# A change to a kernel

A Trainium2 kernel in raw Bass. Each change is traced through the code before it is run; then its result is given, and at the end why.

## The inputs

From the reference program:

~~~python
kernel_name = 'mk_macaron_d1_jaxref_r8_3fba7e'
_drawn_inputs = setup_inputs
def setup_inputs(seed: int=0):
    np.random.seed(seed)
    _w = jnp.asarray
    def _L0_attn_setup():
        import jax, jax.numpy as jnp
        import numpy as np
        H = 16
        W = 64
        NEG = -1000000000.0
        def _neighborhood(t, nb):
            tp = jnp.pad(t, ((0, 0), (W, W), (0, 0), (0, 0)))
            idx = jnp.arange(nb)[:, None] * W + jnp.arange(3 * W)[None, :]
            return tp[:, idx]
        key = jax.random.key(seed)
        k0, k1, k2 = jax.random.split(key, 3)
        B, N, C = (2, 512, 128)
        x = jax.random.normal(k0, (B, N, C), dtype=jnp.float32)
        w_qkv = jax.random.normal(k1, (C, 3 * C), dtype=jnp.float32) * 0.02
        w_out = jax.random.normal(k2, (C, C), dtype=jnp.float32) * 0.02
        b_out = jnp.zeros((C,), dtype=jnp.float32)
        return {'x': x, 'w_qkv': w_qkv, 'w_out': w_out, 'b_out': b_out}
    _L0_attn_in = _L0_attn_setup()
    def _L0_ffn_setup():
        import jax, jax.numpy as jnp
        import numpy as np
        H = 128
        E = 8
        B, S = (4, 256)
        key = jax.random.key(seed)
        k1, k2, k3, k4 = jax.random.split(key, 4)
        x = jax.random.normal(k1, (B, S, H), dtype=jnp.float32)
        wg = jax.random.normal(k2, (H, E), dtype=jnp.float32) * 0.02
        W = jax.random.normal(k3, (E, H, H), dtype=jnp.float32) * 0.02
        b = jax.random.normal(k4, (E, H), dtype=jnp.float32) * 0.02
        return {'x': x, 'wg': wg, 'W': W, 'b': b}
    _L0_ffn_in = _L0_ffn_setup()
    _d = {'L0_attn_x': _L0_attn_in['x'], 'L0_attn_w_qkv': _L0_attn_in['w_qkv'], 'L0_attn_w_out': _L0_attn_in['w_out'], 'L0_attn_b_out': _L0_attn_in['b_out'], 'L0_ffn_wg': _L0_ffn_in['wg'], 'L0_ffn_W': _L0_ffn_in['W'], 'L0_ffn_b': _L0_ffn_in['b']}
    _x0 = _d['L0_attn_x']
    _d['L0_attn_x'] = jax.random.normal(jax.random.fold_in(jax.random.key(seed), 1), (8, 512, 128), dtype=_x0.dtype)
    del _x0
    return _d
def setup_inputs(seed=0):
    import zlib
    import numpy as np
    out = dict(_drawn_inputs(seed))
    spreads = {'L0_attn_b_out': (0.0, 0.1)}
    factors = {'L0_attn_w_qkv': 2.951, 'L0_attn_w_out': 2.901, 'L0_ffn_b': 8.0}
    for name, (base, spread) in spreads.items():
        noise = np.random.default_rng([zlib.crc32(name.encode()), seed]).standard_normal(out[name].shape)
        drawn = base * np.exp(spread * noise) if base else spread * noise
        out[name] = jnp.asarray(drawn.astype(out[name].dtype))
    for name, factor in factors.items():
        out[name] = (out[name] * factor).astype(out[name].dtype)
    return out
~~~

## The kernel

This version passes the check below. Parts that the changes do not touch are left out, as marked.

~~~python
from contextlib import ExitStack
import concourse.bass as bass
from concourse import mybir
F32 = mybir.dt.float32
F16 = mybir.dt.float16
BF16 = mybir.dt.bfloat16
ALU = mybir.AluOpType
ACT = mybir.ActivationFunctionType
AX = mybir.AxisListType
P = 128
NB = 8
SEQ = 512
TILES = SEQ // P
E = 8
CAP = NB * SEQ // E
H = 16
DH = P // H
W = 64
BLOCKS = SEQ // W
HALO = W // 2
KEYS = SEQ + 2 * HALO
G = SEQ // W
C4 = H // 4
TERMS = 3
STACK = 4 * DH * TERMS
SCALE = float(DH) ** -0.5
EPS = 1e-5
NEG = -1.0e9
VW = DH + 1
IDENT = 0
TRI = IDENT + P
ONES = TRI + P
MASKS = ONES + P
HEADS = MASKS + 3 * W
FIRST = HEADS + H
NCONST = FIRST + E
USES = {
    "T": "b_nt a_xt a_gate a_loc b_lg a_gmt a_bias c_ot0 b_pgt b_vg c_ot1 c_ot2 c_ot3 d_xt d_gate d_loc d_gmt d_bias".split(),
    "Y0": "b_q b_v0 c_og0 c_wo0 a_exp0 c_og1 c_wo1 a_exp1 c_og2 c_wo2 c_og3 c_wo3 a_exp2 a_exp3 d_exp0 d_exp1 d_exp2 d_exp3".split(),
    "Y1": "b_k b_v1 c_bt0 a_exp0 c_bt1 a_exp1 c_bt2 c_bt3 a_exp2 a_exp3 d_exp0 d_exp1 d_exp2 d_exp3".split(),
    "O": "c_o0 c_o1 c_o2 b_mt0 c_o3 b_mt1".split(),
    "S0": "c_s0 c_s2 b_s0 b_s1 c_s5 b_s4 b_s5 c_s7".split(),
    "S1": "c_s1 c_s3 c_s4 b_s2 b_s3 c_s6 b_s6 b_s7".split(),
}
def build(nc, x, w_q, w_k, w_v, w_out, b_out, w_gate, w_exp, b_exp, const, out):
    x_v = x.rearrange("b (t p) c -> b p t c", p=P)
    out_v = out.rearrange("b (t p) c -> b p t c", p=P)
    with ExitStack() as ctx:
        def sb(name, shape, dt=F32):
            return ctx.enter_context(nc.sbuf_tensor(name, shape, dt))
        def sem(name):
            return ctx.enter_context(nc.semaphore(name))
        q_dram = nc.dram_tensor("q_parts", (P, TERMS, SEQ), F16).ap()
        k_dram = nc.dram_tensor("k_parts", (P, TERMS, KEYS), F16).ap()
        m_dram = nc.dram_tensor("max_parts", (H, 2, 8, 32), F16).ap()
# ... lines 56 to 66 left out
        onesb = sb("onesb", [P, P], BF16)
        masksb = sb("masksb", [P, 3, W], BF16)
        mhalf = sb("mhalf", [P, TILES])
        x0 = sb("x0", [P, TILES, P])
        x1 = [sb(f"x1_{i}", [P, TILES, P]) for i in range(2)]
        x2 = sb("x2", [P, TILES, P])
        y = sb("y", [P, TILES, P])
# ... lines 74 to 121 left out
        bt = [sb(f"bt{i}", [P, P]) for i in range(2)]
        bank = {n: ctx.enter_context(nc.psum_tensor(f"bank_{n}", [P, 512], F32)) for n in ("T", "Y0", "Y1", "O")}
        for n in ("S0", "S1"):
            bank[n] = ctx.enter_context(nc.psum_tensor(f"bank_{n}", [P, 1024], F32))
        T, Y0, Y1, O = bank["T"], bank["Y0"], bank["Y1"], bank["O"]
        full = {n: sem(f"bank_full_{n}") for n in bank if n != "O"}
        read = {n: sem(f"bank_read_{n}") for n in bank}
        s_bank = {u: n for n in ("S0", "S1") for u in USES[n]}
        per, sems = {}, {}
        def signal(name, count):
            per[name] = count
            sems[name] = sem(name)
# ... lines 134 to 162 left out
        signal("og_ready", TILES)
        signal("y_ready", TILES)
        signal("stored", 16)
        steps = {s: sem(f"dve_steps_{s}") for s in "abcd"}
        LAG = {"a": 0, "b": 1, "c": 2, "d": 2}
        class Round:
            def __init__(self, stages, i, parity):
                self.stages, self.i, self.parity = stages, i, parity
                self.steps = dict.fromkeys("abcd", 0)
                self.claims = dict.fromkeys(USES, 0)
                self.order = {n: [u for u in USES[n] if u[0] in stages] for n in USES}
            def seq(self, stage):
                return self.i - LAG[stage]
            def buf(self, stage):
                return (self.parity + LAG[stage]) % 2
            def position(self, n, use):
# ... lines 179 to 183 left out
            def nth(self, name, k, stage):
                return self.seq(stage) * per[name] + k
            def ran(self, stage, back=1):
                return type(self.i) is not int or self.seq(stage) >= back
            def last(self, name, stage, back=1):
                return (self.seq(stage) - back + 1) * per[name]
            def filled(self, n, use):
                return self.position(n, use) + 1
            def emptied(self, n, use):
                return self.position(n, use) + 2
            def claim(self, n, use):
# ... lines 195 to 200 left out
                self.steps[stage] += 1
                return self.steps[stage]
        def rounds(eng, body):
            body(Round("a", 0, 0))
            body(Round("ab", 1, 1))
            with eng.Fori(0, (NB - 2) // 2) as k:
                body(Round("abcd", 2 * k + 2, 0))
                body(Round("abcd", 2 * k + 3, 1))
            body(Round("bcd", NB, 0))
            body(Round("cd", NB + 1, 1))
        block = ctx.enter_context(nc.Block())
        @block.sync
        def _(sp):
# ... lines 214 to 219 left out
            sp.wait_ge(consts_ready, NCONSTS_READY)
            def sequence(view, i):
                return view[i] if type(i) is int else view[bass.ds(i, 1)].rearrange("b p t c -> p (b t) c")
            def load(r):
                if r.ran("a"):
                    sp.wait_ge(sems["gm_ready0"], r.last("gm_ready0", "a"))
                    sp.nop(nofuse=True)
                if r.ran("a"):
                    sp.wait_ge(sems["x1_ready"], r.last("x1_ready", "a"))
                    sp.nop(nofuse=True)
                sp.dma_start(x0[:, :, :], sequence(x_v, r.seq("a"))).then_inc(sems["x_loaded"], 16)
            def stack(r):
                pb = r.buf("b")
                sp.wait_ge(sems["q_lo_ready"], r.nth("q_lo_ready", 1, "b"))
# ... lines 234 to 246 left out
            def place_max(r):
                for half in range(2):
                    sp.wait_ge(read["O"], r.emptied("O", f"b_mt{half}"))
                    sp.nop(nofuse=True)
                    sp.dma_start(m_dram[:, half, :, :], nmax[:, half, :]).then_inc(sems["max_in_dram"], 16)
# ... lines 252 to 256 left out
            def store(r):
                sp.wait_ge(sems["y_ready"], r.nth("y_ready", TILES, "d"))
                sp.nop(nofuse=True)
                sp.dma_start(sequence(out_v, r.seq("d")), y[:, :, :]).then_inc(sems["stored"], 16)
            def body(r):
                if "a" in r.stages:
                    load(r)
                if "b" in r.stages:
                    stack(r)
# ... lines 266 to 271 left out
            rounds(sp, body)
            sp.wait_ge(sems["stored"], 16 * NB)
        @block.gpsimd
        def _(pool):
            nc.gpsimd.memset(mhalf[:, :], -0.5).then_inc(consts_ready, 1)
            for i in range(2):
                nc.gpsimd.memset(va[i][:, :, :, :], 1.0).then_inc(consts_ready, 1)
            pool.wait_ge(consts_ready, NCONSTS_READY)
            def rsqrt(r, f, stage):
                pool.wait_ge(sems[f"var_ready{f}"], r.nth(f"var_ready{f}", 1, stage))
                nc.gpsimd.tensor_tensor(rstd[f][:, :], ve[f][:, :], mhalf[:, :], ALU.pow).then_inc(sems[f"rstd_ready{f}"], 1)
            def add_bias(r):
                pb = r.buf("b")
                pool.wait_ge(sems["x1_ready"], r.nth("x1_ready", TILES, "b"))
                nc.gpsimd.tensor_tensor(x1b[pb][:, :, :], x1[pb][:, :, :], bout_s[:, :].unsqueeze(1).broadcast_to([P, TILES, P]), ALU.add)\
                    .then_inc(sems["x1b_ready"], 1)
            def global_probs(r):
                pool.wait_ge(sems["kge_ready"], r.nth("kge_ready", 1, "b"))
            def body(r):
                if "b" in r.stages:
                    rsqrt(r, 1, "b")
                if "a" in r.stages:
                    rsqrt(r, 0, "a")
                if "b" in r.stages:
                    add_bias(r)
                if "d" in r.stages:
                    rsqrt(r, 2, "d")
            rounds(pool, body)
        @block.tensor
        def _(pe):
            pe.wait_ge(consts_ready, NCONSTS_READY)
            pe.wait_ge(consts_loaded, 12 * 16)
            def turn(r, f, use, stage):
                pe.wait_ge(read["T"], r.claim("T", use))
                for t in range(TILES):
                    pe.wait_ge(sems[f"xn_ready{f}"], r.nth(f"xn_ready{f}", t + 1, stage))
                    last = nc.tensor.transpose(T[:, t * P:(t + 1) * P], xn[f][:, t, :], ident)
                last.then_inc(full["T"], 1)
            def gate(r, f, stage):
                pe.wait_ge(read["T"], r.emptied("T", stage + "_xt"))
                pe.wait_ge(read["T"], r.claim("T", stage + "_gate"))
                for t in range(TILES):
                    last = nc.tensor.matmul(T[:, t * E:(t + 1) * E], xt[f][:, t * P:(t + 1) * P], wg_s[:, :], start=True, stop=True,
                                            skip_group_check=True)
                last.then_inc(full["T"], 1)
            def locations(r, f, stage):
                pe.wait_ge(sems[f"hot_ready{f}"], r.nth(f"hot_ready{f}", 1, stage))
# ... lines 319 to 328 left out
            def gates_turned(r, f, stage):
                pe.wait_ge(sems[f"gm_ready{f}"], r.nth(f"gm_ready{f}", 1, stage))
                pe.wait_ge(read["T"], r.claim("T", stage + "_gmt"))
                nc.tensor.transpose(T[0:TILES * E, 0:P], gm[f][:, :, :].rearrange("p t e -> p (t e)"), ident).then_inc(full["T"], 1)
            def bias(r, f, stage):
                pe.wait_ge(read["T"], r.emptied("T", stage + "_gmt"))
                pe.wait_ge(read["T"], r.claim("T", stage + "_bias"))
                nc.tensor.matmul(T[:, :], gmt[f][:, :], bexp_s[:, :], start=True, stop=True, skip_group_check=True).then_inc(full["T"], 1)
            def experts(r, f, stage, t):
                for n in range(2):
                    pe.wait_ge(read[f"Y{n}"], r.claim(f"Y{n}", f"{stage}_exp{t}"))
                    nc.tensor.matmul(bank[f"Y{n}"][:, :], xt[f][:, t * P:(t + 1) * P], we_s[:, n * 512:(n + 1) * 512], start=True,
                                     stop=True, skip_group_check=True).then_inc(full[f"Y{n}"], 1)
# ... lines 342 to 347 left out
            def values(r):
                for n in range(2):
                    pe.wait_ge(read[f"Y{n}"], r.claim(f"Y{n}", f"b_v{n}"))
                    for m in range(4):
                        at = (4 * n + m) * W
                        last = nc.tensor.matmul(bank[f"Y{n}"][:, m * P:(m + 1) * P], nt[:, at:at + P], wv_s[:, :], start=True, stop=True,
                                                skip_group_check=True)
                    last.then_inc(full[f"Y{n}"], 1)
            def global_logits(r):
                pe.wait_ge(sems["kge_ready"], r.nth("kge_ready", 1, "b"))
# ... lines 358 to 368 left out
            def global_values(r):
                pe.wait_ge(sems["xgr_ready"], r.nth("xgr_ready", 1, "b"))
                pe.wait_ge(read["T"], r.claim("T", "b_vg"))
                nc.tensor.matmul(T[:, 0:P], xgr[:, :, :].rearrange("p h g -> p (h g)"), wv_s[:, :], start=True, stop=True,
                                 skip_group_check=True).then_inc(full["T"], 1)
# ... lines 374 to 391 left out
            def maxima_turned(r, half):
                s = f"b_s{4 * half + 3}"
                pe.wait_ge(read[s_bank[s]], r.emptied(s_bank[s], s))
                pe.wait_ge(read["O"], r.claim("O", f"b_mt{half}"))
                nc.tensor.transpose(O[:, 0:P], rmax[:, half, :, :, :].rearrange("p h n v -> p (h n v)"), ident).then_inc(sems["max_turned"], 1)
            def weigh(r, n):
                pb = r.buf("c")
                pe.wait_ge(read[s_bank[f"c_s{n}"]], r.emptied(s_bank[f"c_s{n}"], f"c_s{n}"))
                if n % 2 == 0:
                    pe.wait_ge(read["O"], r.claim("O", f"c_o{n // 2}"))
                for h in range(H):
                    j, c = h // 4, h % 4
                    last = nc.tensor.matmul(O[32 * c:32 * c + VW, j * P + (n % 2) * W:j * P + (n % 2 + 1) * W], va[pb][:, n, h, :],
                                            pr[n % 2][:, h, :], start=True, stop=True, skip_group_check=True)
                last.then_inc(sems["weighed"], 1)
            def weighed_turned(r, t):
                pe.wait_ge(read["O"], r.emptied("O", f"c_o{t}"))
                pe.wait_ge(read["T"], r.claim("T", f"c_ot{t}"))
                for j in range(4):
                    last = nc.tensor.transpose(T[:, j * P:(j + 1) * P], osb[t % 2][:, j * P:(j + 1) * P], ident)
                last.then_inc(full["T"], 1)
            def global_out(r, t):
                pe.wait_ge(read["Y0"], r.claim("Y0", f"c_og{t}"))
                pb = r.buf("c")
                nc.tensor.matmul(Y0[:, 0:P], pgt[pb][:, t * P:(t + 1) * P], vge[pb][:, :, :].rearrange("p h d -> p (h d)"), start=True,
                                 stop=True, skip_group_check=True).then_inc(full["Y0"], 1)
            def out_turned(r, t):
                pe.wait_ge(read["Y0"], r.emptied("Y0", f"c_og{t}"))
                pe.wait_ge(read["Y1"], r.claim("Y1", f"c_bt{t}"))
                nc.tensor.transpose(Y1[:, 0:P], og[t % 2][:, :], ident).then_inc(full["Y1"], 1)
            def project(r, t):
                pe.wait_ge(read["Y1"], r.emptied("Y1", f"c_bt{t}"))
                pe.wait_ge(read["Y0"], r.claim("Y0", f"c_wo{t}"))
                nc.tensor.matmul(Y0[:, 0:P], bt[t % 2][:, :], wo_s[:, :], start=True, stop=True, skip_group_check=True)\
                    .then_inc(full["Y0"], 1)
            def body(r):
                a, b, c, d = (s in r.stages for s in "abcd")
                if b:
                    turn(r, 1, "b_nt", "b")
                if a:
                    turn(r, 0, "a_xt", "a")
                if c:
                    logits(r, "c", 0)
                if b:
                    q_k(r)
                if c:
                    logits(r, "c", 1)
                    weigh(r, 0)
                if a:
                    gate(r, 0, "a")
                if b:
                    values(r)
                if c:
                    logits(r, "c", 2)
                    weigh(r, 1)
                if a:
                    locations(r, 0, "a")
                if b:
                    global_logits(r)
                if c:
                    logits(r, "c", 3)
                    weigh(r, 2)
                if a:
                    gates_turned(r, 0, "a")
                    bias(r, 0, "a")
                if c:
                    weighed_turned(r, 0)
                    global_out(r, 0)
                if b:
                    global_turned(r)
                    global_values(r)
                if c:
                    logits(r, "c", 4)
                    out_turned(r, 0)
                    weigh(r, 3)
                    project(r, 0)
                if a:
                    experts(r, 0, "a", 0)
                if b:
                    logits(r, "b", 0)
                if c:
                    weighed_turned(r, 1)
                    global_out(r, 1)
                if b:
                    logits(r, "b", 2)
                if c:
                    weigh(r, 4)
                    out_turned(r, 1)
                    project(r, 1)
                if b:
                    logits(r, "b", 1)
                if a:
                    experts(r, 0, "a", 1)
                if c:
                    logits(r, "c", 5)
                if b:
                    logits(r, "b", 3)
                if c:
                    weigh(r, 5)
                    logits(r, "c", 6)
                if b:
                    logits(r, "b", 4)
                if c:
                    weighed_turned(r, 2)
                    global_out(r, 2)
                if b:
                    maxima_turned(r, 0)
                if c:
                    weigh(r, 6)
                    out_turned(r, 2)
                if b:
                    logits(r, "b", 6)
                    logits(r, "b", 5)
                if c:
                    project(r, 2)
                if b:
                    logits(r, "b", 7)
                if c:
                    logits(r, "c", 7)
                    weigh(r, 7)
                    weighed_turned(r, 3)
                    global_out(r, 3)
                    out_turned(r, 3)
                    project(r, 3)
                if a:
                    experts(r, 0, "a", 2)
                if d:
                    turn(r, 2, "d_xt", "d")
                if a:
                    experts(r, 0, "a", 3)
                if d:
                    gate(r, 1, "d")
                    experts(r, 1, "d", 0)
                    locations(r, 1, "d")
                    gates_turned(r, 1, "d")
                    bias(r, 1, "d")
                if b:
                    maxima_turned(r, 1)
                if d:
                    for t in range(1, TILES):
                        experts(r, 1, "d", t)
            rounds(pe, body)
        @block.scalar
        def _(act):
            act.wait_ge(consts_ready, NCONSTS_READY)
            def evacuate(r, n, use, dst, src, scale=1.0):
                act.wait_ge(full[n], r.filled(n, use))
                nc.scalar.activation(dst, src, ACT.Copy, scale=scale).then_inc(read[n], 1)
            def normalise(r, f, stage, src):
                act.wait_ge(sems[f"shift_ready{f}"], r.nth(f"shift_ready{f}", 1, stage))
                for t in range(TILES):
                    nc.scalar.activation(xn[f][:, t, :], src[:, t, :], ACT.Identity, bias=shift[f][:, t:t + 1], scale=rstd[f][:, t:t + 1])\
                        .then_inc(sems[f"xn_ready{f}"], 1)
            def exp(r, n):
                use = f"c_s{n}"
                s = s_bank[use]
                act.wait_ge(full[s], r.filled(s, use))
                if n >= 2:
                    act.wait_ge(sems["weighed"], r.nth("weighed", n - 1, "c"))
                else:
                    if r.ran("c"):
                        act.wait_ge(sems["weighed"], r.last("weighed", "c"))
                nc.scalar.activation(pr[n % 2][:, :, :].rearrange("p h w -> p (h w)"), bank[s][:, :], ACT.Exp).then_inc(read[s], 1)
            def gate_exp(r, f, stage):
                act.wait_ge(read["T"], r.emptied("T", f"{stage}_gate"))
                nc.scalar.activation(lexp[f][:, :, :], lsub[f][:, :, :], ACT.Exp).then_inc(sems[f"lexp_ready{f}"], 1)
# ... lines 558 to 560 left out
            def higher_parts(r):
# ... lines 562 to 566 left out
                nc.scalar.activation(q3[:, 0:3:2, :], qf[:, :].unsqueeze(1).broadcast_to([P, 2, SEQ]), ACT.Copy).then_inc(sems["q_hi_ready"], 1)
                act.wait_ge(read["Y1"], r.emptied("Y1", "b_k"))
                nc.scalar.activation(k3[:, 0:2, HALO:HALO + SEQ], kf[:, :].unsqueeze(1).broadcast_to([P, 2, SEQ]), ACT.Copy)\
                    .then_inc(sems["k_hi_ready"], 1)
            def global_tokens(r):
                act.wait_ge(read["T"], r.emptied("T", "b_nt"))
                nc.scalar.activation(xgr[:, :, :], nt[:, HALO:HALO + SEQ:W].unsqueeze(1).broadcast_to([P, H, G]), ACT.Copy)\
                    .then_inc(sems["xgr_ready"], 1)
            def values(r):
                for n in range(2):
                    evacuate(r, f"Y{n}", f"b_v{n}", va[r.buf("b")][:, 4 * n:4 * n + 4, :, 0:DH],
                             bank[f"Y{n}"][:, :].rearrange("p (n h d) -> p n h d", n=4, h=H))
            def global_exp(r):
                act.wait_ge(read["T"], r.emptied("T", "b_lg"))
                nc.scalar.activation(lge[:, :, :], lgs[:, :, :], ACT.Exp).then_inc(sems["lge_ready"], 1)
            def pair(r, t):
                act.wait_ge(sems["weighed"], r.nth("weighed", 2 * t + 2, "c"))
                nc.scalar.activation(osb[t % 2][:, :], O[:, :], ACT.Copy).then_inc(read["O"], 1)
            def body(r):
                a, b, c, d = (s in r.stages for s in "abcd")
                if b:
                    normalise(r, 1, "b", x1[r.buf("b")])
                    evacuate(r, "T", "b_nt", nt[:, HALO:HALO + SEQ], T[:, :])
                if a:
                    normalise(r, 0, "a", x0)
                    evacuate(r, "T", "a_xt", xt[0][:, :], T[:, :])
                if c:
                    exp(r, 0)
                if b:
                    fp32_qk(r)
                    higher_parts(r)
                if c:
                    exp(r, 1)
                if a:
                    gate_exp(r, 0, "a")
                if b:
                    values(r)
                    global_tokens(r)
                if c:
                    exp(r, 2)
                if b:
                    global_exp(r)
                if c:
                    pair(r, 0)
                    exp(r, 3)
                if a:
                    evacuate(r, "T", "a_gmt", gmt[0][:, :], T[0:TILES * E, 0:P])
                if b:
                    evacuate(r, "T", "b_pgt", pgt[r.buf("b")][:, :], T[:, :])
                if c:
                    exp(r, 4)
                    evacuate(r, "Y1", "c_bt0", bt[0][:, :], Y1[:, 0:P])
                    pair(r, 1)
                    evacuate(r, "Y1", "c_bt1", bt[1][:, :], Y1[:, 0:P])
                    exp(r, 5)
                    exp(r, 6)
                    pair(r, 2)
                    evacuate(r, "Y1", "c_bt2", bt[0][:, :], Y1[:, 0:P])
                    exp(r, 7)
                    pair(r, 3)
                    evacuate(r, "Y1", "c_bt3", bt[1][:, :], Y1[:, 0:P])
                if d:
                    normalise(r, 2, "d", x2)
                    evacuate(r, "T", "d_xt", xt[1][:, :], T[:, :])
                    gate_exp(r, 1, "d")
                    evacuate(r, "T", "d_gmt", gmt[1][:, :], T[0:TILES * E, 0:P])
            rounds(act, body)
        @block.vector
        def _(dve):
# ... lines 636 to 663 left out
            def shifts(r, f, stage):
                dve.wait_ge(sems[f"rstd_ready{f}"], r.nth(f"rstd_ready{f}", 1, stage))
                nc.vector.scalar_tensor_tensor(out=shift[f][:, :], in0=mv[f][:, :, 0], scalar=-1.0, in1=rstd[f][:, :], op0=ALU.mult,
                                               op1=ALU.mult).then_inc(sems[f"shift_ready{f}"], 1)
            def each(ap):
                return ap.unsqueeze(2).broadcast_to([P, TILES, E])
            def route(r, f, stage):
                g = T[:, 0:TILES * E].rearrange("p (t e) -> p t e", e=E)
                dve.wait_ge(full["T"], r.filled("T", f"{stage}_gate"))
                nc.vector.tensor_reduce(lmax[f][:, :], g, AX.X, ALU.max).then_inc(steps[stage], 1)
                dve.wait_ge(steps[stage], r.step(stage, r.mark(stage)))
                nc.vector.tensor_tensor(lsub[f][:, :, :], g, each(lmax[f][:, :]), ALU.subtract).then_inc(read["T"], 1)
# ... lines 676 to 703 left out
            def residual(r, f, stage, src):
                dve.wait_ge(full["T"], r.filled("T", f"{stage}_bias"))
                nc.vector.tensor_tensor(acc[f][:, :, :], T[:, :].rearrange("p (t c) -> p t c", t=TILES), src[:, :, :], ALU.add)\
                    .then_inc(read["T"], 1)
# ... lines 708 to 740 left out
                                        kf[:, ::W].unsqueeze(1).broadcast_to([P, H, G]), ALU.mult).then_inc(sems["kge_ready"], 1)
# ... lines 742 to 749 left out
            def global_probs(r):
                dve.wait_ge(sems["lge_ready"], r.nth("lge_ready", 1, "b"))
                nc.vector.tensor_reduce(lgr[:, :], lge[:, :, :], AX.X, ALU.add).then_inc(steps["b"], 1)
                dve.wait_ge(steps["b"], r.step("b", r.mark("b")))
                nc.vector.reciprocal(lgi[:, :], lgr[:, :]).then_inc(steps["b"], 1)
                dve.wait_ge(steps["b"], r.step("b", r.mark("b")))
                nc.vector.tensor_tensor(pg[:, :, :], lge[:, :, :], all_g(lgi[:, :]), ALU.mult).then_inc(sems["pg_ready"], 1)
            def global_values(r):
                dve.wait_ge(full["T"], r.filled("T", "b_vg"))
                nc.vector.tensor_tensor(vge[r.buf("b")][:, :, :], T[:, 0:P].rearrange("p (h d) -> p h d", d=DH),
                                        heads.unsqueeze(2).broadcast_to([P, H, DH]), ALU.mult).then_inc(read["T"], 1)
            def block_max(r, n):
                use = f"b_s{n}"
                s = s_bank[use]
                dve.wait_ge(full[s], r.filled(s, use))
                nc.vector.tensor_reduce(rmax[:, n // 4, :, n % 4, :], bank[s][:, :].rearrange("p (h v q) -> p h v q", v=2, q=32), AX.X,
                                        ALU.max, apply_transpose=True).then_inc(read[s], 1)
            def query_max(r, half):
                dve.wait_ge(sems["max_turned"], r.nth("max_turned", half + 1, "b"))
                nc.vector.tensor_reduce(nmax[:, half, :], O[:, 0:P].rearrange("p (k q) -> p q k", k=4), AX.X, ALU.max, negate=True)\
                    .then_inc(read["O"], 1)
            def normalise(r, t):
                dve.wait_ge(full["T"], r.filled("T", f"c_ot{t}"))
                o = T[:, :].rearrange("p (h u) -> p h u", u=32)
                nc.vector.reciprocal(rl[t % 2][:, :], o[:, :, DH]).then_inc(steps["c"], 1)
                dve.wait_ge(steps["c"], r.step("c", r.mark("c")))
                nc.vector.tensor_tensor(ol[t % 2][:, :, :], o[:, :, 0:DH], rl[t % 2][:, :].unsqueeze(2).broadcast_to([P, H, DH]), ALU.mult)\
                    .then_inc(read["T"], 1)
                dve.wait_ge(full["Y0"], r.filled("Y0", f"c_og{t}"))
                dve.wait_ge(read["T"], r.emptied("T", f"c_ot{t}"))
                nc.vector.tensor_tensor(og[t % 2][:, :], ol[t % 2][:, :, :].rearrange("p h d -> p (h d)"), Y0[:, 0:P], ALU.add)\
                    .then_inc(read["Y0"], 1)
            def attention_out(r, t):
                dve.wait_ge(full["Y0"], r.filled("Y0", f"c_wo{t}"))
                nc.vector.tensor_tensor(x2[:, t, :], Y0[:, 0:P], x1b[r.buf("c")][:, t, :], ALU.add).then_inc(read["Y0"], 1)
            def body(r):
                a, b, c, d = (s in r.stages for s in "abcd")
                xb, xa = x1[r.buf("b")], x1[r.buf("a")]
                if b:
                    dve.wait_ge(sems["x1_ready"], r.nth("x1_ready", TILES, "b"))
                    statistics(r, 1, "b", xb)
                if a:
                    dve.wait_ge(sems["x_loaded"], r.nth("x_loaded", 16, "a"))
                    statistics(r, 0, "a", x0)
                if b:
                    shifts(r, 1, "b")
                if a:
                    shifts(r, 0, "a")
                if b:
                    lower_parts(r)
                if a:
                    route(r, 0, "a")
                    choose(r, 0, "a")
                if a:
                    keep(r, 0, "a")
                if b:
                    global_shift(r)
                if b:
                    global_probs(r)
                if a:
                    residual(r, 0, "a", x0)
                if c:
                    normalise(r, 0)
                if b:
                    global_values(r)
                if c:
                    attention_out(r, 0)
                if a:
                    combine(r, 0, "a", 0, xa, "x1_ready")
                if b:
                    block_max(r, 0)
                if c:
                    normalise(r, 1)
                    attention_out(r, 1)
                if b:
                    block_max(r, 2)
                    block_max(r, 1)
                if a:
                    combine(r, 0, "a", 1, xa, "x1_ready")
                if b:
                    block_max(r, 3)
                    block_max(r, 4)
                if c:
                    normalise(r, 2)
                if b:
                    query_max(r, 0)
                    block_max(r, 6)
                    block_max(r, 5)
                if c:
                    attention_out(r, 2)
                if b:
                    block_max(r, 7)
                if c:
                    normalise(r, 3)
                    attention_out(r, 3)
                if d:
                    dve.wait_ge(read["Y0"], r.emptied("Y0", "c_wo3"))
                    statistics(r, 2, "d", x2)
                if a:
                    combine(r, 0, "a", 2, xa, "x1_ready")
                if d:
                    shifts(r, 2, "d")
                if a:
                    combine(r, 0, "a", 3, xa, "x1_ready")
                if d:
                    route(r, 1, "d")
                    choose(r, 1, "d")
                    keep(r, 1, "d")
                if d:
                    residual(r, 1, "d", x2)
                if b:
                    query_max(r, 1)
                if d:
                    if r.ran("d"):
                        dve.wait_ge(sems["stored"], r.last("stored", "d"))
                    for t in range(TILES):
                        combine(r, 1, "d", t, y, "y_ready")
                for s, n in DVE_STEPS.items():
                    assert s not in r.stages or r.steps[s] == n, (s, r.steps[s])
            rounds(dve, body)
DVE_STEPS = {"a": 33, "b": 5, "c": 4, "d": 33}
NCONSTS_READY = 3 + 14
def constants(np):
    c = np.zeros((P, NCONST), np.float32)
# ... lines 874 to 884 left out
def kernel(**inputs):
# ... lines 886 to 902 left out
    aps = [nc.dram_tensor(n, v.shape, mybir.dt.from_np(v.dtype), kind="ExternalInput").ap() for n, v in arrays.items()]
    out = nc.dram_tensor("out", (NB, SEQ, P), F32, kind="ExternalOutput").ap()
# ... lines 905 to 908 left out
~~~

## The check

Each version is built for the chip and then run in the instruction-level simulator with its race detector on. The run must end, and the outputs must be finite and agree with the reference within bounds. A version can fail by a data race, a semaphore race, a deadlock, NaN or inf, wrong values, a read of memory that it has not written, or a refusal by the build. The simulator fills memory that was never written with NaN and refuses most reads of bytes that still belong to an earlier tile.

## Change 1, to the kernel above

~~~diff
--- before.py
+++ after.py
@@ -38,9 +38,9 @@
     "T": "b_nt a_xt a_gate a_loc b_lg a_gmt a_bias c_ot0 b_pgt b_vg c_ot1 c_ot2 c_ot3 d_xt d_gate d_loc d_gmt d_bias".split(),
     "Y0": "b_q b_v0 c_og0 c_wo0 a_exp0 c_og1 c_wo1 a_exp1 c_og2 c_wo2 c_og3 c_wo3 a_exp2 a_exp3 d_exp0 d_exp1 d_exp2 d_exp3".split(),
     "Y1": "b_k b_v1 c_bt0 a_exp0 c_bt1 a_exp1 c_bt2 c_bt3 a_exp2 a_exp3 d_exp0 d_exp1 d_exp2 d_exp3".split(),
-    "O": "c_o0 c_o1 c_o2 b_mt0 c_o3 b_mt1".split(),
-    "S0": "c_s0 c_s2 b_s0 b_s1 c_s5 b_s4 b_s5 c_s7".split(),
-    "S1": "c_s1 c_s3 c_s4 b_s2 b_s3 c_s6 b_s6 b_s7".split(),
+    "O": "c_o0 c_o1 c_o2 c_o3 b_mt0 b_mt1".split(),
+    "S0": "c_s0 c_s2 c_s4 c_s6 b_s0 b_s2 b_s4 b_s6".split(),
+    "S1": "c_s1 c_s3 c_s5 c_s7 b_s1 b_s3 b_s5 b_s7".split(),
 }
 def build(nc, x, w_q, w_k, w_v, w_out, b_out, w_gate, w_exp, b_exp, const, out):
     x_v = x.rearrange("b (t p) c -> b p t c", p=P)
@@ -67,7 +67,7 @@
         onesb = sb("onesb", [P, P], BF16)
         masksb = sb("masksb", [P, 3, W], BF16)
         mhalf = sb("mhalf", [P, TILES])
-        x0 = sb("x0", [P, TILES, P])
+        x0 = [sb(f"x0_{i}", [P, TILES, P]) for i in range(2)]
         x1 = [sb(f"x1_{i}", [P, TILES, P]) for i in range(2)]
         x2 = sb("x2", [P, TILES, P])
         y = sb("y", [P, TILES, P])
@@ -163,12 +163,12 @@
         signal("og_ready", TILES)
         signal("y_ready", TILES)
         signal("stored", 16)
-        steps = {s: sem(f"dve_steps_{s}") for s in "abcd"}
-        LAG = {"a": 0, "b": 1, "c": 2, "d": 2}
+        steps = {s: sem(f"dve_steps_{s}") for s in "pabcd"}
+        LAG = {"p": -1, "a": 0, "b": 1, "c": 2, "d": 2}
         class Round:
             def __init__(self, stages, i, parity):
                 self.stages, self.i, self.parity = stages, i, parity
-                self.steps = dict.fromkeys("abcd", 0)
+                self.steps = dict.fromkeys("pabcd", 0)
                 self.claims = dict.fromkeys(USES, 0)
                 self.order = {n: [u for u in USES[n] if u[0] in stages] for n in USES}
             def seq(self, stage):
@@ -201,11 +201,14 @@
                 self.steps[stage] += 1
                 return self.steps[stage]
         def rounds(eng, body):
-            body(Round("a", 0, 0))
-            body(Round("ab", 1, 1))
-            with eng.Fori(0, (NB - 2) // 2) as k:
-                body(Round("abcd", 2 * k + 2, 0))
-                body(Round("abcd", 2 * k + 3, 1))
+            body(Round("p", -1, 1))
+            body(Round("pa", 0, 0))
+            body(Round("pab", 1, 1))
+            body(Round("pabcd", 2, 0))
+            with eng.Fori(0, (NB - 4) // 2) as k:
+                body(Round("pabcd", 2 * k + 3, 1))
+                body(Round("pabcd", 2 * k + 4, 0))
+            body(Round("abcd", NB - 1, 1))
             body(Round("bcd", NB, 0))
             body(Round("cd", NB + 1, 1))
         block = ctx.enter_context(nc.Block())
@@ -221,13 +224,13 @@
             def sequence(view, i):
                 return view[i] if type(i) is int else view[bass.ds(i, 1)].rearrange("b p t c -> p (b t) c")
             def load(r):
-                if r.ran("a"):
-                    sp.wait_ge(sems["gm_ready0"], r.last("gm_ready0", "a"))
+                if r.ran("p"):
+                    sp.wait_ge(sems["var_ready0"], r.last("var_ready0", "p"))
                     sp.nop(nofuse=True)
-                if r.ran("a"):
-                    sp.wait_ge(sems["x1_ready"], r.last("x1_ready", "a"))
+                if r.ran("p", 2):
+                    sp.wait_ge(sems["x1_ready"], r.last("x1_ready", "p", 2))
                     sp.nop(nofuse=True)
-                sp.dma_start(x0[:, :, :], sequence(x_v, r.seq("a"))).then_inc(sems["x_loaded"], 16)
+                sp.dma_start(x0[r.buf("p")][:, :, :], sequence(x_v, r.seq("p"))).then_inc(sems["x_loaded"], 16)
             def stack(r):
                 pb = r.buf("b")
                 sp.wait_ge(sems["q_lo_ready"], r.nth("q_lo_ready", 1, "b"))
@@ -259,7 +262,7 @@
                 sp.nop(nofuse=True)
                 sp.dma_start(sequence(out_v, r.seq("d")), y[:, :, :]).then_inc(sems["stored"], 16)
             def body(r):
-                if "a" in r.stages:
+                if "p" in r.stages:
                     load(r)
                 if "b" in r.stages:
                     stack(r)
@@ -285,17 +288,15 @@
                 pool.wait_ge(sems["x1_ready"], r.nth("x1_ready", TILES, "b"))
                 nc.gpsimd.tensor_tensor(x1b[pb][:, :, :], x1[pb][:, :, :], bout_s[:, :].unsqueeze(1).broadcast_to([P, TILES, P]), ALU.add)\
                     .then_inc(sems["x1b_ready"], 1)
-            def global_probs(r):
-                pool.wait_ge(sems["kge_ready"], r.nth("kge_ready", 1, "b"))
             def body(r):
                 if "b" in r.stages:
-                    rsqrt(r, 1, "b")
-                if "a" in r.stages:
-                    rsqrt(r, 0, "a")
-                if "b" in r.stages:
                     add_bias(r)
+                if "p" in r.stages:
+                    rsqrt(r, 0, "p")
                 if "d" in r.stages:
                     rsqrt(r, 2, "d")
+                if "a" in r.stages:
+                    rsqrt(r, 1, "a")
             rounds(pool, body)
         @block.tensor
         def _(pe):
@@ -425,111 +426,118 @@
                 nc.tensor.matmul(Y0[:, 0:P], bt[t % 2][:, :], wo_s[:, :], start=True, stop=True, skip_group_check=True)\
                     .then_inc(full["Y0"], 1)
             def body(r):
-                a, b, c, d = (s in r.stages for s in "abcd")
+                p, a, b, c, d = (s in r.stages for s in "pabcd")
                 if b:
                     turn(r, 1, "b_nt", "b")
+                if c:
+                    logits(r, "c", 0)
                 if a:
                     turn(r, 0, "a_xt", "a")
                 if c:
-                    logits(r, "c", 0)
+                    logits(r, "c", 1)
                 if b:
                     q_k(r)
                 if c:
-                    logits(r, "c", 1)
                     weigh(r, 0)
                 if a:
                     gate(r, 0, "a")
+                if c:
+                    logits(r, "c", 2)
                 if b:
                     values(r)
                 if c:
-                    logits(r, "c", 2)
                     weigh(r, 1)
                 if a:
                     locations(r, 0, "a")
+                if c:
+                    logits(r, "c", 3)
                 if b:
                     global_logits(r)
                 if c:
-                    logits(r, "c", 3)
                     weigh(r, 2)
                 if a:
                     gates_turned(r, 0, "a")
+                if c:
+                    logits(r, "c", 4)
+                if a:
                     bias(r, 0, "a")
                 if c:
+                    weigh(r, 3)
                     weighed_turned(r, 0)
                     global_out(r, 0)
+                    logits(r, "c", 5)
+                    out_turned(r, 0)
                 if b:
                     global_turned(r)
+                if c:
+                    weigh(r, 4)
+                    project(r, 0)
+                    logits(r, "c", 6)
+                if b:
                     global_values(r)
-                if c:
-                    logits(r, "c", 4)
-                    out_turned(r, 0)
-                    weigh(r, 3)
-                    project(r, 0)
                 if a:
                     experts(r, 0, "a", 0)
-                if b:
-                    logits(r, "b", 0)
-                if c:
+                if c:
+                    weigh(r, 5)
                     weighed_turned(r, 1)
                     global_out(r, 1)
-                if b:
-                    logits(r, "b", 2)
-                if c:
-                    weigh(r, 4)
+                    logits(r, "c", 7)
                     out_turned(r, 1)
+                    weigh(r, 6)
                     project(r, 1)
                 if b:
-                    logits(r, "b", 1)
+                    logits(r, "b", 0)
                 if a:
                     experts(r, 0, "a", 1)
                 if c:
-                    logits(r, "c", 5)
-                if b:
-                    logits(r, "b", 3)
-                if c:
-                    weigh(r, 5)
-                    logits(r, "c", 6)
-                if b:
-                    logits(r, "b", 4)
-                if c:
+                    weigh(r, 7)
                     weighed_turned(r, 2)
                     global_out(r, 2)
                 if b:
-                    maxima_turned(r, 0)
-                if c:
-                    weigh(r, 6)
+                    logits(r, "b", 1)
+                if c:
                     out_turned(r, 2)
                 if b:
-                    logits(r, "b", 6)
-                    logits(r, "b", 5)
+                    logits(r, "b", 2)
                 if c:
                     project(r, 2)
-                if b:
-                    logits(r, "b", 7)
-                if c:
-                    logits(r, "c", 7)
-                    weigh(r, 7)
                     weighed_turned(r, 3)
                     global_out(r, 3)
+                if b:
+                    logits(r, "b", 3)
+                if c:
                     out_turned(r, 3)
                     project(r, 3)
                 if a:
                     experts(r, 0, "a", 2)
+                if b:
+                    logits(r, "b", 4)
+                if a:
+                    experts(r, 0, "a", 3)
+                if b:
+                    logits(r, "b", 5)
                 if d:
                     turn(r, 2, "d_xt", "d")
-                if a:
-                    experts(r, 0, "a", 3)
+                if b:
+                    maxima_turned(r, 0)
                 if d:
                     gate(r, 1, "d")
+                if b:
+                    logits(r, "b", 6)
+                if d:
                     experts(r, 1, "d", 0)
+                if b:
+                    logits(r, "b", 7)
+                if d:
                     locations(r, 1, "d")
                     gates_turned(r, 1, "d")
                     bias(r, 1, "d")
                 if b:
                     maxima_turned(r, 1)
                 if d:
-                    for t in range(1, TILES):
-                        experts(r, 1, "d", t)
+                    experts(r, 1, "d", 1)
+                    experts(r, 1, "d", 2)
+                    experts(r, 1, "d", 3)
             rounds(pe, body)
         @block.scalar
         def _(act):
@@ -583,52 +591,59 @@
                 act.wait_ge(sems["weighed"], r.nth("weighed", 2 * t + 2, "c"))
                 nc.scalar.activation(osb[t % 2][:, :], O[:, :], ACT.Copy).then_inc(read["O"], 1)
             def body(r):
-                a, b, c, d = (s in r.stages for s in "abcd")
-                if b:
-                    normalise(r, 1, "b", x1[r.buf("b")])
+                p, a, b, c, d = (s in r.stages for s in "pabcd")
+                if b:
                     evacuate(r, "T", "b_nt", nt[:, HALO:HALO + SEQ], T[:, :])
-                if a:
-                    normalise(r, 0, "a", x0)
+                if c:
+                    exp(r, 0)
+                if a:
                     evacuate(r, "T", "a_xt", xt[0][:, :], T[:, :])
-                if c:
-                    exp(r, 0)
                 if b:
                     fp32_qk(r)
+                if c:
+                    exp(r, 1)
+                if b:
                     higher_parts(r)
                 if c:
-                    exp(r, 1)
+                    exp(r, 2)
                 if a:
                     gate_exp(r, 0, "a")
                 if b:
                     values(r)
                     global_tokens(r)
                 if c:
-                    exp(r, 2)
+                    exp(r, 3)
+                    pair(r, 0)
                 if b:
                     global_exp(r)
                 if c:
-                    pair(r, 0)
-                    exp(r, 3)
+                    exp(r, 4)
                 if a:
                     evacuate(r, "T", "a_gmt", gmt[0][:, :], T[0:TILES * E, 0:P])
+                if c:
+                    pair(r, 1)
+                    exp(r, 5)
+                    evacuate(r, "Y1", "c_bt0", bt[0][:, :], Y1[:, 0:P])
                 if b:
                     evacuate(r, "T", "b_pgt", pgt[r.buf("b")][:, :], T[:, :])
                 if c:
-                    exp(r, 4)
-                    evacuate(r, "Y1", "c_bt0", bt[0][:, :], Y1[:, 0:P])
-                    pair(r, 1)
-                    evacuate(r, "Y1", "c_bt1", bt[1][:, :], Y1[:, 0:P])
-                    exp(r, 5)
                     exp(r, 6)
                     pair(r, 2)
+                    exp(r, 7)
+                    evacuate(r, "Y1", "c_bt1", bt[1][:, :], Y1[:, 0:P])
+                if p:
+                    normalise(r, 0, "p", x0[r.buf("p")])
+                if c:
+                    pair(r, 3)
                     evacuate(r, "Y1", "c_bt2", bt[0][:, :], Y1[:, 0:P])
-                    exp(r, 7)
-                    pair(r, 3)
                     evacuate(r, "Y1", "c_bt3", bt[1][:, :], Y1[:, 0:P])
                 if d:
                     normalise(r, 2, "d", x2)
                     evacuate(r, "T", "d_xt", xt[1][:, :], T[:, :])
                     gate_exp(r, 1, "d")
+                if a:
+                    normalise(r, 1, "a", x1[r.buf("a")])
+                if d:
                     evacuate(r, "T", "d_gmt", gmt[1][:, :], T[0:TILES * E, 0:P])
             rounds(act, body)
         @block.vector
@@ -782,92 +797,101 @@
             def attention_out(r, t):
                 dve.wait_ge(full["Y0"], r.filled("Y0", f"c_wo{t}"))
                 nc.vector.tensor_tensor(x2[:, t, :], Y0[:, 0:P], x1b[r.buf("c")][:, t, :], ALU.add).then_inc(read["Y0"], 1)
+            def layernorm_x(r):
+                dve.wait_ge(sems["x_loaded"], r.nth("x_loaded", 16, "p"))
+                statistics(r, 0, "p", x0[r.buf("p")])
+            def layernorm_x1(r):
+                dve.wait_ge(sems["x1_ready"], r.nth("x1_ready", TILES, "a"))
+                statistics(r, 1, "a", x1[r.buf("a")])
+            def layernorm_x2(r):
+                dve.wait_ge(read["Y0"], r.emptied("Y0", "c_wo3"))
+                statistics(r, 2, "d", x2)
+            def combine_out(r):
+                if r.ran("d"):
+                    dve.wait_ge(sems["stored"], r.last("stored", "d"))
+                for t in range(TILES):
+                    combine(r, 1, "d", t, y, "y_ready")
             def body(r):
-                a, b, c, d = (s in r.stages for s in "abcd")
-                xb, xa = x1[r.buf("b")], x1[r.buf("a")]
-                if b:
-                    dve.wait_ge(sems["x1_ready"], r.nth("x1_ready", TILES, "b"))
-                    statistics(r, 1, "b", xb)
-                if a:
-                    dve.wait_ge(sems["x_loaded"], r.nth("x_loaded", 16, "a"))
-                    statistics(r, 0, "a", x0)
-                if b:
-                    shifts(r, 1, "b")
-                if a:
-                    shifts(r, 0, "a")
+                p, a, b, c, d = (s in r.stages for s in "pabcd")
                 if b:
                     lower_parts(r)
                 if a:
                     route(r, 0, "a")
                     choose(r, 0, "a")
-                if a:
                     keep(r, 0, "a")
                 if b:
                     global_shift(r)
-                if b:
                     global_probs(r)
                 if a:
-                    residual(r, 0, "a", x0)
+                    residual(r, 0, "a", x0[r.buf("a")])
                 if c:
                     normalise(r, 0)
+                    attention_out(r, 0)
                 if b:
                     global_values(r)
-                if c:
-                    attention_out(r, 0)
-                if a:
-                    combine(r, 0, "a", 0, xa, "x1_ready")
+                if a:
+                    combine(r, 0, "a", 0, x1[r.buf("a")], "x1_ready")
+                if c:
+                    normalise(r, 1)
+                if p:
+                    layernorm_x(r)
+                if c:
+                    attention_out(r, 1)
+                if a:
+                    combine(r, 0, "a", 1, x1[r.buf("a")], "x1_ready")
                 if b:
                     block_max(r, 0)
-                if c:
-                    normalise(r, 1)
-                    attention_out(r, 1)
+                if p:
+                    shifts(r, 0, "p")
+                if c:
+                    normalise(r, 2)
+                if b:
+                    block_max(r, 1)
+                if c:
+                    attention_out(r, 2)
                 if b:
                     block_max(r, 2)
-                    block_max(r, 1)
-                if a:
-                    combine(r, 0, "a", 1, xa, "x1_ready")
+                if c:
+                    normalise(r, 3)
                 if b:
                     block_max(r, 3)
+                if c:
+                    attention_out(r, 3)
+                if d:
+                    layernorm_x2(r)
+                if a:
+                    combine(r, 0, "a", 2, x1[r.buf("a")], "x1_ready")
+                if d:
+                    shifts(r, 2, "d")
+                if b:
                     block_max(r, 4)
-                if c:
-                    normalise(r, 2)
-                if b:
+                if a:
+                    combine(r, 0, "a", 3, x1[r.buf("a")], "x1_ready")
+                    layernorm_x1(r)
+                if b:
+                    block_max(r, 5)
+                if a:
+                    shifts(r, 1, "a")
+                if d:
+                    route(r, 1, "d")
+                if b:
+                    block_max(r, 6)
                     query_max(r, 0)
-                    block_max(r, 6)
-                    block_max(r, 5)
-                if c:
-                    attention_out(r, 2)
+                if d:
+                    choose(r, 1, "d")
                 if b:
                     block_max(r, 7)
-                if c:
-                    normalise(r, 3)
-                    attention_out(r, 3)
-                if d:
-                    dve.wait_ge(read["Y0"], r.emptied("Y0", "c_wo3"))
-                    statistics(r, 2, "d", x2)
-                if a:
-                    combine(r, 0, "a", 2, xa, "x1_ready")
-                if d:
-                    shifts(r, 2, "d")
-                if a:
-                    combine(r, 0, "a", 3, xa, "x1_ready")
-                if d:
-                    route(r, 1, "d")
-                    choose(r, 1, "d")
+                if d:
                     keep(r, 1, "d")
-                if d:
                     residual(r, 1, "d", x2)
                 if b:
                     query_max(r, 1)
                 if d:
-                    if r.ran("d"):
-                        dve.wait_ge(sems["stored"], r.last("stored", "d"))
-                    for t in range(TILES):
-                        combine(r, 1, "d", t, y, "y_ready")
+                    combine_out(r)
                 for s, n in DVE_STEPS.items():
                     assert s not in r.stages or r.steps[s] == n, (s, r.steps[s])
             rounds(dve, body)
-DVE_STEPS = {"a": 33, "b": 5, "c": 4, "d": 33}
+DVE_STEPS = {"p": 2, "a": 33, "b": 3, "c": 4, "d": 33}
 NCONSTS_READY = 3 + 14
 def constants(np):
     c = np.zeros((P, NCONST), np.float32)
~~~

### Trace

1. Hunks in order. `USES`: O becomes c_o0..c_o3, b_mt0, b_mt1; S0 takes the even c then even b logits, S1 the odd. `x0` becomes two tiles. A stage `p` gets a step semaphore and `LAG` -1. `rounds` gains rounds -1 and an explicit round 2 and 7, with the loop over 3..6. `load` has new waits and a buffer index. Pool loses the unused `global_probs` and reorders its `rsqrt` calls. The PE, ACT and DVE bodies are reordered: LayerNorm of x moves to `p`, LayerNorm of x1 from `b` to `a`. `DVE_STEPS` becomes p 2, a 33, b 3.

2. Round indices. p has seq i+1: rounds -1..6 give 0..7. The loop count is (8-4)//2 = 2, giving rounds 3,4 and 5,6. a runs 0..7, b in 1..8, c and d in 2..9. Each sequence passes every stage once. Buffers: round -1 has parity 1, so `buf("p")` = 0, and round 0 has `buf("a")` = 0; round 0 loads slot 1, round 1 has `buf("a")` = 1. In round 6, p fills slot 1 and round 7 reads slot 1. The names agree.

3. Does a load overwrite an x0 slot still in use? Round 1 loads seq 2 into slot 0. `r.last("x1_ready", "p", 2)` is (2-2+1)*4 = 4: seq 0 has been combined. `residual` precedes `combine` on DVE, and the experts' matmuls needed `xn`, hence ACT's finished read of x0. Middle trip, round 4: seq 5, wait 16, seq 3 combined. Last, round 6: seq 7, wait 24, seq 5. In round 0 `r.ran("p", 2)` is 1 >= 2, false, and slot 1 is fresh. The first wait, `var_ready0 >= seq(p)`, means the previous load was consumed, so two DMAs do not share `x_loaded` in flight. Closed.

4. Do the PE claims keep the table order? T: b_nt, a_xt, a_gate, a_loc, b_lg, a_gmt, a_bias, c_ot0, b_pgt, b_vg, c_ot1..3, then d: equal. Y0: q, v0, og0, wo0, exp0, og1, wo1, exp1, og2, wo2, og3, wo3, exp2, exp3, d: equal. Y1 likewise, with bt2, bt3 before exp2. O: weigh 0,2,4,6, then both maxima. S0 and S1: c 0..7 precede b 0..7. Filtering absent stages keeps the order. `claim` and `position` are left out; no use belongs to p, and `emptied` against `filled` keeps one use per bank at a time, so no two engines meet in a PSUM bank.

5. Step counts. Old b was 5 with `statistics`; new b is 3 and p is 2. a loses one `statistics` and gains one, staying 33. `statistics` is left out, but the three figures agree with two steps per call.

6. Is xn[1] overwritten early, now that `normalise(r, 1, "a", ...)` runs at the end of round i? ACT earlier in that round evacuates `b_nt`, waiting for `full["T"]` of the transposes that read the old xn[1]. xn[0] is likewise guarded by the `a_xt` evacuation. Round 0 writes xn[1] first and round 1 reads it with `xn_ready1` counted by b: seq 0, the same sequence. shift[1] and rstd[1]: DVE's `route` in round i waited for `a_gate`, which PE issued after `b_nt`, after `xn_ready1`. shift[0] is closed by the same gate after `a_xt`.

7. x1 and x1b. Round i's Pool `add_bias` writes x1b slot (i+1)%2, last read by `attention_out` in round i-1. It waits for the fourth `x1_ready` of round i-1, and DVE places `attention_out(r, 3)` before `combine(... 2 ...)` and `3`. Closed. Does `attention_out` read x1b too soon? No printed wait on `x1b_ready` appears, but Pool issues an `rsqrt` after `add_bias` in the same round (round 1: p and a; round 7: d and a; round 8: d), and DVE's `shifts` waits for it before the next round. The same waits free x1 for `combine` two rounds on. Per core the Pool runs its instructions in order, and the Trainium skill (GPSIMD Engine Reference) has completion need all eight cores. Closed.

8. Removed waits: DVE no longer begins with x1/x statistics and shifts. `lower_parts` therefore starts earlier; its body is left out. Its qf, kf come through this round's `q_k`, after all of last round's PE work, including the logits that used stacked data. No printed line opens a gap.

9. Deadlock, first part of a full round. ACT `exp(2)` needs `weigh(0)` and logits 2: both are issued before PE values. PE `locations` needs DVE `choose`; `gate_exp` on ACT comes after exp 2 and before values, so it can run. PE logits 3 follow, then exp 3 and pair 0 (weigh 1 done). `weigh(2)` claims O after pair 0. `gates_turned` needs `keep` and the b_lg read; logits 4 then serve exp 4, after which ACT evacuates a_gmt and `bias` runs; weigh 3 then frees pair 1.

10. Middle part. weigh 4 needs pair 1 and exp 4. logits 5 feed exp 5; ACT then evacuates c_bt0, b_pgt, allowing `project(0)` and `global_values`. DVE does normalise 0, attention_out 0, global_values, combine 0 in that PE order. weigh 5 feeds pair 2; og1 waits for combine 0; logits 7 feed exp 7; c_bt1 follows. weigh 6 needs pair 2, already ahead of exp 7 on ACT. ACT's `normalise` for p waits for DVE's shift, which lies behind combine 1 and block_max 0; PE issues b logits 0 and experts 1 before anything needing ACT's later pair 3. Runs.

11. Tail. Pool's order 0, 2, 1 equals DVE's order of statistics 0, 2, 1. attention_out 3 comes after block_max 3, whose logits PE issues before project 3. `route` d needs `gate`, behind maxima 0 (needs b_s3 and pair 3). block_max 6 and query_max 0 precede `choose`; PE issues logits 6, 7 before `locations`. experts d1 come after maxima 1; DVE's query_max 1 precedes combine_out. No cycle. SP's load in round i needs only round i-1.

12. osb reuse: pair 2 follows the c_bt0 evacuation, hence weighed_turned 0; pair 3 follows c_bt1, hence weighed_turned 1. Next round's pairs follow c_bt2 and c_bt3. pr reuse is held by `weighed >= n-1`. va and pgt: ACT waits for this round's filled bank, behind last round's readers on PE.

13. rmax: `maxima_turned` waits for b_s3 or b_s7 only. DVE now runs block_max in ascending order, 3 and 7 last of each half, and the Trainium skill (PSUM page) calls the VectorE queue strict FIFO, while FIFO issue alone is no visibility promise. Each half's wait is on the final `block_max` of that half, and the PSUM page has an increment on an engine instruction fire on completion. Block 2 and block 3 have other instructions between, 6 and 7 likewise, and PE's claim of b_s3 or b_s7 already waited for the previous S1 use. Closed for the printed order.

14. Space grows by 2 KiB per partition; the total cannot be formed. One more semaphore is needed. Operands keep their engines and memories.

15. No fault was found. The riskiest new access is the load into the alternate x0 slot, closed by `r.last("x1_ready", "p", 2)`; the residual doubt is in the unseen stack and position code. The forecast is a pass.

Verdict before the run: it passes the check (chance of passing: 86 in 100).

### Result

The version passed the check.

## Why change 1 passed

A near version failed with a semaphore race:

~~~text
SemaphoreRace: DVE (I-5350) waits for semaphore $132 x_loaded >= 16, which can be met by SP (I-66) (incremented it to 16) and also by SP (I-67) (incremented it to 32): on hardware the wait may pass after either.
~~~

From that version to this one:

~~~diff
--- before.py
+++ after.py
@@ -225,4 +225,7 @@
                 return view[i] if type(i) is int else view[bass.ds(i, 1)].rearrange("b p t c -> p (b t) c")
             def load(r):
+                if r.ran("p"):
+                    sp.wait_ge(sems["var_ready0"], r.last("var_ready0", "p"))
+                    sp.nop(nofuse=True)
                 if r.ran("p", 2):
                     sp.wait_ge(sems["x1_ready"], r.last("x1_ready", "p", 2))
~~~

The place most easily broken is the shared count on `x_loaded`. Both x0 slots load through this one semaphore, and DVE waits in round -1 for `r.nth("x_loaded", 16, "p")`, which is 0·16 + 16 = 16.

In round 0 SP loads sequence 1 into slot 1. `r.ran("p", 2)` is 1 >= 2, false, so the `x1_ready` wait is skipped. Only `sp.wait_ge(sems["var_ready0"], r.last("var_ready0", "p"))` holds that load: it waits for 1, the statistics of sequence 0, which come after DVE's wait for 16. The second DMA therefore starts after the first wait has passed.

The near version lacks that wait. The loads of rounds -1 and 0 go out with nothing between them, and the message says the wait for 16 can be met by SP (I-66), to 16, or SP (I-67), to 32. Those are likely the two loads. Separate slots do not help, because the count is shared.

The rule behind the message: an increment that the wait does not count must be ordered after the wait, or after the increments that the wait counts. The Trainium skill's DMA page agrees: two DMAs in flight on one semaphore can let a wait pass before the first has landed. The chip was not run.

The starting kernel guarded its load with `gm_ready0` and `x1_ready` of the previous sequence, under `r.ran("a")`.

The trace in hindsight. The forecast was right. Step 3 decided it: it tied the `var_ready0` wait to two DMAs sharing `x_loaded`, the very fault of the near version. Step 15 named the `x1_ready` wait as the closing line, which does not act in round 0; the deciding line is the one in step 3.

Step 13 is false in "Block 2 and block 3 have other instructions between": in round 1, stages `pab`, `normalise(r, 3)` is absent and the two are adjacent on DVE. Before the first maxima PE also claims S0 for `b_s4`, after `b_s2` in `USES`.

Steps 4, 5, 8 and 9 lean on left-out bodies. The pass settles, for the simulator only, the doubt about stack and position.

To carry over. When a load is moved ahead into a second buffer but keeps one completion semaphore, check that each load waits for the previous load's completion or for the consumer that waited on its count, including the early rounds where the buffer-reuse wait is skipped.
